# A change to a kernel

A Trainium2 kernel in raw Bass. Each change is traced through the code before it is run; then its result is given, and at the end why.

## The inputs

From the reference program:

~~~python
kernel_name = 'mk_decoder_postln_d1_seqx_r2_754a04'
~~~

The reference program's inputs, by name, type and shape:

~~~text
x: float32 [4, 2048, 512]
ctx_1024: float32 [4, 154, 512]
fside_1x16xSxS2_0: float32 [1, 16, 2048, 154]
L0_attn_Wq: float32 [512, 512]
L0_attn_Wk: float32 [512, 512]
L0_attn_fc1_w: float32 [16, 1]
L0_attn_fc1_b: float32 [16]
L0_attn_fc2_w: float32 [512, 16]
L0_attn_fc2_b: float32 [512]
L0_xattn_w_out: float32 [512, 512]
L0_ffn_W_in: float32 [512, 2048]
L0_ffn_b_in: float32 [2048]
L0_ffn_W_out: float32 [2048, 512]
L0_ffn_b_out: float32 [512]
~~~

## The kernel

This version passes the check below. Parts that the changes do not touch are left out, as marked.

~~~python
# ... lines 1 to 6 stand in the diff
BF16 = mybir.dt.bfloat16
ALU = mybir.AluOpType
ACT = mybir.ActivationFunctionType
AX = mybir.AxisListType
RMAX = bass.bass_isa.ReduceOp.max
P = 128
BATCH, SEQ, DIM = 4, 2048, 512
KEYS = 154
HEADS = 16
HD = DIM // HEADS
INNER = 16
FF = 2048
KC = DIM // P
BLK = 512
EPS = 1e-5
FC2_ROWS = 6 * (INNER + 1)
KPAD = 160
KTAIL = 32
# ... lines 25 to 32 stand in the diff
    YSCALE = 2.0 ** -8
    ZMAX = 5e17
    OVERFLOW = float(np.finfo(np.float32).max) * YSCALE ** 2
    JOBS = 2 * KC
    BF16_MAX = (2.0 - 2.0 ** -7) * 2.0 ** 127
    with ExitStack() as ctx:
# ... lines 39 to 49 stand in the diff
        fc1_wb = sb("fc1_wb", [P, INNER + 1], F32)
        fc1_bb = sb("fc1_bb", [P, INNER + 1], F32)
        fc2_f = sb("fc2_f", [FC2_ROWS, DIM], F32)
        fc2_part = sb("fc2_part", [FC2_ROWS, DIM], BF16)
        fc2_sum = sb("fc2_sum", [FC2_ROWS, DIM], F32)
# ... lines 55 to 65 stand in the diff
        part = sb("part", [P, 2, 4, 2], F32)
        o_sum = sb("o_sum", [P, 4], F32)
        pre = sb("pre", [P, 4, INNER + 1], F32)
        h_parts = sb("h_parts", [P, 4, FC2_ROWS], BF16)
        hT = sb("hT", [FC2_ROWS, BLK], BF16)
# ... lines 71 to 78 left out
        kb_stage = sb("kb_stage", [P, 4 * KEYS], F32)
# ... lines 80 to 89 left out
        consts_in = sem("consts_in")
        tables_in = sem("tables_in")
        x1_out = [sem(f"x1_out{i}") for i in range(2)]
        keys_in = sem("keys_in")
        ks_out = sem("ks_out")
        kb_out = sem("kb_out")
# ... lines 96 to 104 left out
        proj_done = sem("proj_done")
        raw_ready = sem("raw_ready")
        rope_products = sem("rope_products")
        rope_half = sem("rope_half")
        rope_ready = sem("rope_ready")
        scores_ready = sem("scores_ready")
        exp_done = sem("exp_done")
# ... lines 112 to 114 left out
        hT_ready = sem("hT_ready")
        a_ready = sem("a_ready")
        xs_ready = sem("xs_ready")
        y_ready = sem("y_ready")
# ... lines 119 to 128 left out
        PIECES = [(i, k0, min(1024, (i + 1) * P - k0)) for i in range(SEQ // P) for k0 in range(0, (i + 1) * P, 1024)]
        NPIECE = len(PIECES)
# ... lines 131 to 133 left out
        NBLOCKS = BATCH * BLOCKS
        def at(b, j, off):
            return b + (j + off) // BLOCKS, (j + off) % BLOCKS
        def inside(b, j):
            return not isinstance(b, int) or 0 <= b * BLOCKS + j < NBLOCKS
        def counts(value):
            return not isinstance(value, int) or value > 0
        def over_steps(eng, step):
            step(-1, BLOCKS - 1)
            for j in range(BLOCKS):
                step(0, j)
            with eng.Fori(1, BATCH - 1) as b:
                for j in range(BLOCKS):
                    step(b, j)
            for j in range(BLOCKS):
# ... lines 149 to 155 stand in the diff
            sp.dma_start(xc[:, 0], x_cols[0, :, 0:BLK].rearrange("(c p) t -> p c t", p=P)).then_inc(xc_in[0], 16)
            sp.dma_start(w_stage[:, 1], wq_cols.rearrange("(c p) o -> p c o", p=P)).then_inc(weights_in[1], 16)
            sp.dma_start(xc[:, 1], x_cols[0, :, BLK:2 * BLK].rearrange("(c p) t -> p c t", p=P)).then_inc(xc_in[1], 16)
            def step(b, j):
                if inside(*at(b, j, 2)) and not (isinstance(b, int) and b < 0):
                    nb, nj = at(b, j, 2)
                    sp.wait_ge(x_lo_ready, b * BLOCKS + j + 1)
                    sp.dma_start(xc[:, nj % 2], x_cols[bass.ds(nb, 1), :, nj * BLK:(nj + 1) * BLK].rearrange(
                        "b (c p) t -> p (b c) t", p=P)).then_inc(xc_in[nj % 2], 16)
                if inside(b, j):
                    n = b * BLOCKS + j if isinstance(b, int) else sp.snap(b * BLOCKS + j)
# ... lines 167 to 172 left out
        def _(pool):
            pool.memset(minus_half[:], -0.5).then_inc(consts_set, 1)
            pool.dma_start(ident_f[:], identity).then_inc(consts_in, 16)
            pool.dma_start(cos_sb[:], rope_cos.rearrange("(c p) t -> p c t", p=P)).then_inc(tables_in, 16)
            pool.dma_start(sin_sb[:], rope_sin.rearrange("(c p) t -> p c t", p=P)).then_inc(tables_in, 16)
            pool.dma_start(mask_sb[:], causal_bias).then_inc(consts_in, 16)
            pool.dma_start(fc2_f[:], fc2_stack).then_inc(consts_in, 16)
            pool.dma_start(fc2_pick[:], fc2_select).then_inc(consts_in, 16)
            pool.wait_ge(consts_set, 3)
            pool.dma_start(fc1_wb[:, 0:INNER], fc1_w.rearrange("d a -> a d").to_broadcast([P, INNER])).then_inc(consts_in, 16)
            pool.dma_start(fc1_bb[:, 0:INNER], fc1_b.rearrange("(a d) -> a d", a=1).to_broadcast([P, INNER])).then_inc(consts_in, 16)
            def root_and_store(b, j):
# ... lines 185 to 188 left out
                pool.tensor_tensor(stats[:, 3, :], var[:], minus_half[:], ALU.pow).then_inc(rstd_ready, 1)
                pool.wait_ge(x1_ready, 4 * (n + 1))
                pool.dma_start(x1_rows[bass.ds(b, 1), j * BLK:(j + 1) * BLK, :].rearrange("b (t p) d -> p (b t) d", p=P),
                               x1[:, j % 2]).then_inc(x1_out[j % 2], 16)
# ... lines 193 to 199 left out
            def split_keys(b, j):
# ... lines 201 to 204 left out
                if counts(n):
                    pool.wait_ge(ks_out, 16 * n)
                    pool.wait_ge(kb_out, 16 * n)
# ... lines 208 to 214 left out
                pool.dma_start(ks_dram[bass.ds(b, 1), :, j * 4 * KPAD:(j + 1) * 4 * KPAD].rearrange(
                    "b r k -> r (b k)"), ks16[:]).then_inc(ks_out, 16)
                pool.dma_start(kb_dram[bass.ds(b, 1), :, j * 4 * KEYS:(j + 1) * 4 * KEYS].rearrange(
                    "b r k -> r (b k)"), kb16[:]).then_inc(kb_out, 16)
                load_keys(*at(b, j, 1))
            def step(b, j):
                if isinstance(b, int) and b < 0:
# ... lines 222 to 232 stand in the diff
                if not inside(b, j):
                    return
                n = b * BLOCKS + j
                act.wait_ge(proj_done, n * JOBS + job + 1)
                if job % KC == 0 and counts(n * 2 + job // KC):
                    act.wait_ge(rope_ready, n * 2 + job // KC - 1)
                act.activation(raw[:, job // KC, job % KC, :], ps_proj[job % 2][:], ACT.Copy,
                               scale=1.0 / WSCALE).then_inc(raw_ready, 1)
            def exps(b, j, lo, hi):
                if not inside(b, j):
                    return
                for s in [s for s, piece in enumerate(PIECES) if piece[0] // 4 == j][lo:hi]:
                    i, k0, w = PIECES[s]
                    act.wait_ge(scores_ready, b * NPIECE + s + 1)
                    if i % 4 == 0 and k0 == 0 and counts(b * BLOCKS + j - 1):
                        act.wait_ge(o_ready, b * BLOCKS + j - 1)
                    if counts(b * NPIECE + s - 1):
                        act.wait_ge(exp_done, b * NPIECE + s - 1)
                    act.activation(exp_out[:, s % 2, 0:w], ps_s[s % 2][:, 0:w], ACT.Exp, scale=SCORE_SCALE,
                                   accum_out=part[:, j % 2, i % 4, k0 // 1024:k0 // 1024 + 1]).then_inc(exp_done, 1)
            def attn_relu(b, j):
                if not inside(b, j):
                    return
                n = b * BLOCKS + j
                act.wait_ge(pre_T, n + 1)
                if counts(n):
                    act.wait_ge(a_ready, 4 * n)
                act.activation(hT[:, :], ps_h16[0:FC2_ROWS, 0:BLK], ACT.Copy).then_inc(hT_ready, 1)
            def squares(b, j, t):
                if not inside(b, j):
                    return
                n = b * BLOCKS + j
                act.wait_ge(z_ready, 4 * n + t + 1)
                if counts(4 * n + t):
                    act.wait_ge(sq_ready, 4 * n + t)
                if t == 0 and counts(n):
                    act.wait_ge(var_ready, n)
                act.activation(sq_out[:], y[:, j % 2, t, :], ACT.Square,
                               accum_out=stats[:, 2, t:t + 1]).then_inc(sq_ready, 1)
            def scale_rows(b, j):
                if not inside(b, j):
                    return
                n = b * BLOCKS + j
                act.wait_ge(xr_in[j % 2], 16 * (b * 2 + j // 2 + 1))
                if counts(n):
                    act.wait_ge(y_ready, 4 * n)
                act.activation(xs[:], xr[:, j % 2], ACT.Copy, scale=YSCALE).then_inc(xs_ready, 1)
# ... lines 280 to 294 stand in the diff
            dve.memset(fc1_wb[:], 0.0).then_inc(consts_set, 1)
            dve.memset(fc1_bb[:], 1.0).then_inc(consts_set, 1)
# ... lines 297 to 304 left out
            def split(b, j):
# ... lines 306 to 308 left out
                if counts(n - 1):
                    dve.wait_ge(proj_done, (n - 1) * JOBS)
                dve.wait_ge(xc_in[j % 2], 16 * (b * 2 + j // 2 + 1))
                dve.tensor_copy(x_hi[:, j % 2], xc[:, j % 2]).then_inc(x_hi_ready, 1)
                dve.wait_ge(x_hi_ready, n + 1)
                dve.tensor_tensor(x_lo[:, j % 2], xc[:, j % 2], x_hi[:, j % 2], ALU.subtract).then_inc(x_lo_ready, 1)
            def rope_parts(b, j, m):
# ... lines 316 to 320 left out
                dve.wait_ge(raw_ready, n * JOBS + KC * (m + 1))
                if isinstance(n, int) and n == 0:
                    dve.wait_ge(tables_in, 32)
                if counts(2 * n + m):
                    dve.wait_ge(rope_ready, 2 * n + m)
                for q, (a, t) in enumerate(((x_1, cos_b), (x_2, sin_b), (x_2, cos_b), (x_1, sin_b))):
                    dve.tensor_tensor(rope_t[:, q], a, t, ALU.mult).then_inc(rope_products, 1)
            def rope_sums(b, j, m):
# ... lines 329 to 331 left out
                if m == 0:
                    dst = kT[:, :, j * BLK:(j + 1) * BLK]
                    if counts(b * NPIECE):
                        dve.wait_ge(scores_ready, b * NPIECE)
                else:
                    dst = qT[:, j % 2]
                    before, jb = at(b, j, -2)
                    if inside(before, jb):
                        dve.wait_ge(scores_ready, before * NPIECE + done_after[jb])
                dve.wait_ge(rope_products, 4 * r + 2)
                dve.tensor_tensor(dst[:, 0:2, :], rope_t[:, 0], rope_t[:, 1], ALU.subtract).then_inc(rope_half, 1)
                dve.wait_ge(rope_products, 4 * r + 4)
                dve.wait_ge(rope_half, r + 1)
                dve.tensor_tensor(dst[:, 2:4, :], rope_t[:, 2], rope_t[:, 3], ALU.add).then_inc(rope_ready, 1)
            def first_layer(b, j):
# ... lines 347 to 349 left out
                dve.wait_ge(exp_done, b * NPIECE + done_after[j])
# ... lines 351 to 376 left out
            def residual(b, j):
                if not inside(b, j):
                    return
                n = b * BLOCKS + j
                dve.wait_ge(xs_ready, n + 1)
                if counts(n):
                    dve.wait_ge(x1_ready, 4 * n)
                for t in range(4):
                    dve.wait_ge(a_ready, 4 * n + t + 1)
                    dve.scalar_tensor_tensor(out=y[:, j % 2, t, :], in0=ps_a[:], scalar=1.0,
                                             in1=xs[:, t, :], op0=ALU.mult, op1=ALU.add,
                                             accum_out=stats[:, 0, t:t + 1]).then_inc(y_ready, 1)
                    dve.wait_ge(y_ready, 4 * n + t + 1)
                    dve.tensor_scalar(stats[:, 1, t:t + 1], stats[:, 0, t:t + 1], -1.0 / DIM, None,
                                      ALU.mult).then_inc(mean_ready, 1)
                    dve.wait_ge(mean_ready, 4 * n + t + 1)
                    dve.tensor_scalar(y[:, j % 2, t, :], y[:, j % 2, t, :], stats[:, 1, t:t + 1], ZMAX,
                                      ALU.add, ALU.min).then_inc(z_half, 1)
                    dve.wait_ge(z_half, 4 * n + t + 1)
                    dve.tensor_scalar(y[:, j % 2, t, :], y[:, j % 2, t, :], -ZMAX, None,
                                      ALU.max).then_inc(z_ready, 1)
# ... lines 398 to 410 left out
            def normalise(b, j):
# ... lines 412 to 418 left out
                if counts(16 * (b * 2 + j // 2)):
                    dve.wait_ge(x1_out[j % 2], 16 * (b * 2 + j // 2))
# ... lines 421 to 426 left out
            dve.wait_ge(consts_in, 6 * 16)
# ... lines 428 to 442 left out
                dve.scalar_tensor_tensor(out=fc2_sb[:], in0=fc2_f[:], scalar=fc2_pick[:, 2:3], in1=fc2_sum[:],
                                         op0=ALU.mult, op1=ALU.add).then_inc(operands_ready, 1)
# ... lines 445 to 453 stand in the diff
                normalise(*at(b, j, -1))
                first_layer(b, j)
# ... lines 456 to 458 left out
        @block.tensor
        def _(pe):
            def project(b, j, m, o):
                if not inside(b, j):
                    return
                n = b * BLOCKS + j
                job = m * KC + o
# ... lines 466 to 469 left out
                if counts(n * JOBS + job - 1):
                    pe.wait_ge(raw_ready, n * JOBS + job - 1)
                terms = [(w, x_, c) for w, x_ in ((w_hi, x_hi), (w_lo, x_hi), (w_hi, x_lo)) for c in range(KC)]
                for s, (w, x_, c) in enumerate(terms):
# ... lines 474 to 486 stand in the diff
                        wh = min(BLK, w - h)
                        out = ps_s[s % 2][:, h:h + wh]
                        for c in range(KC):
                            if c == KC - 1 and k0 + h + wh == (i + 1) * P:
                                pe.matmul(ps_s[s % 2][:, h + wh - P:h + wh], ident_bf[:], mask_sb[:],
                                          start=False, stop=False)
                            mm = pe.matmul(out, qT[:, j % 2, c, (i % 4) * P:(i % 4 + 1) * P],
                                           kT[:, c, k0 + h:k0 + h + wh], start=(c == 0), stop=(c == KC - 1))
                    mm.then_inc(scores_ready, 1)
            def transpose_pre(b, j):
                if not inside(b, j):
                    return
                n = b * BLOCKS + j
                pe.wait_ge(pre_step, 9 * (n + 1))
                if counts(n):
                    pe.wait_ge(hT_ready, n)
                for t in range(4):
                    mm = pe.transpose(ps_h16[0:FC2_ROWS, t * P:(t + 1) * P], h_parts[:, t, :], ident_bf[:])
                mm.then_inc(pre_T, 1)
            def second_layer(b, j, t):
                if not inside(b, j):
                    return
                n = b * BLOCKS + j
                pe.wait_ge(hT_ready, n + 1)
                if isinstance(n, int) and n == 0 and t == 0:
                    pe.wait_ge(operands_ready, 9)
                if counts(4 * n + t):
                    pe.wait_ge(y_ready, 4 * n + t)
                pe.matmul(ps_a[:], hT[:, t * P:(t + 1) * P], fc2_sb[:], start=True, stop=True).then_inc(a_ready, 1)
# ... lines 516 to 533 stand in the diff
        def sb(name, shape, dt):
            return ctx.enter_context(nc.sbuf_tensor(name, shape, dt))
        def sem(name):
            return ctx.enter_context(nc.semaphore(name))
        def pair(name):
# ... lines 539 to 559 stand in the diff
        comb = sb("comb", [P, 2, 2, P], F32)
        comb_hi = sb("comb_hi", [P, 2, 2, P], F16)
        comb_lo = sb("comb_lo", [P, 2, 2, P], F16)
        combT = sb("combT", [P, 2, 2, KC, BLK], F16)
# ... lines 564 to 574 left out
        ps_m = [ctx.enter_context(nc.psum_tensor(f"ps_m{i}", [P, 512], F32)) for i in range(2)]
        ps_l = [ctx.enter_context(nc.psum_tensor(f"ps_l{i}", [P, 512], F32)) for i in range(2)]
        ps_o = [ctx.enter_context(nc.psum_tensor(f"ps_o{i}", [P, 512], F32)) for i in range(2)]
# ... lines 578 to 584 stand in the diff
        wo_in = sem("wo_in")
        half_set = sem("half_set")
# ... lines 587 to 592 left out
        bt_in = [sem(f"bt_in{g}") for g in range(GROUPS)]
# ... lines 594 to 602 left out
        exp_done = sem("exp_done2")
# ... lines 604 to 612 left out
        y_ready = sem("y_ready2")
        bn_ready = sem("bn_ready")
        mv_ready = sem("mv_ready")
        vare_ready = sem("vare_ready")
        rstd_ready = sem("rstd_ready2")
# ... lines 618 to 624 stand in the diff
        def inside(n, i):
            return not isinstance(n, int) or 0 <= 4 * n + i < QUARTERS
# ... lines 627 to 647 left out
        def first(n):
            return isinstance(n, int) and n == 0
# ... lines 650 to 652 left out
        def _(sp):
# ... lines 654 to 673 left out
                                       stack[:, t % 2].rearrange("p h d -> p (h d)")).then_inc(st_in[t % 2], 16)
            def load_x1(s, b, t):
# ... lines 676 to 681 stand in the diff
                sp.dma_start(x1t[:, t % 2], x1_rows[b].rearrange("(s t p) d -> s t p d", t=4, p=P)[
                    bass.ds(s, 1), t].rearrange("s p d -> p (s d)")).then_inc(x1_in[t % 2], 16)
            def load_residual(s, b, t):
# ... lines 685 to 687 left out
                if not (isinstance(s, int) and tile < 2):
                    sp.wait_ge(y_ready, tile - 1)
                sp.dma_start(xres[:, t % 2], x1_rows[b].rearrange("(n p) d -> n p d", p=P)[
                    bass.ds(4 * s + t, 1)].rearrange("n p d -> p (n d)")).then_inc(xres_in[t % 2], 16)
            def load_bias(s, g):
                sp.dma_start(bt_main[:, g], bias_main[4 * g:4 * g + 4].rearrange("h k (s t) -> k h s t", t=BLK)[
                    :, :, bass.ds(s, 1), :].rearrange("k h s t -> k h (s t)")).then_inc(bt_in[g], 16)
                sp.dma_start(bt_tail[:, g], bias_tail[g].rearrange("k (s t) -> k s t", t=BLK)[
                    :, bass.ds(s, 1), :].rearrange("k s t -> k (s t)")).then_inc(bt_in[g], 16)
            def load_kb(b, e):
                sp.dma_start(kb[:, e], kb_dram[b]).then_inc(kb_in[e], 16)
            def load_ks(b, e):
                rows = ks_dram[b].rearrange("r (h k) -> r h k", h=HEADS)
                sp.dma_start(ks[0:3 * HD, e], rows[0:3 * HD]).then_inc(ks_in[e], 16)
                sp.dma_start(ks[3 * HD:STACK, e], rows[3 * HD:STACK]).then_inc(ks_in[e], 16)
# ... lines 703 to 723 stand in the diff
                    load_x1(*span_at(s, b, i, 7))
                if n < 0:
                    return
                load_residual(*span_at(s, b, i, -6))
                if isinstance(s, int) and n == 0 and i < 2:
                    load_bias(0, 2 + i)
                if isinstance(s, int) and n == 0 and i == 2:
                    w_chunks = w_out.rearrange("(c p) n -> p c n", p=P)
# ... lines 732 to 735 left out
                if i == 0 and not (isinstance(s, int) and n >= UNITS - 2):
                    sp.wait_ge(mx_done, 32 * (n + 1))
                    load_kb((b + 2) % BATCH, b % 2)
# ... lines 739 to 752 left out
        def _(pool):
            pool.memset(minus_half[:], -0.5).then_inc(half_set, 1)
            def load_rows(s, t):
                pool.dma_start(b_rows[:, t], bias_rows.rearrange("h (s t p) k -> t p h s k", t=4, p=P)[
                    t, :, :, bass.ds(s, 1), :].rearrange("p h s k -> p h (s k)")).then_inc(rows_in[t], 16)
# ... lines 758 to 782 left out
            def finish(s, b, t):
# ... lines 784 to 791 left out
                pool.tensor_tensor(spacer[:], minus_half[:], minus_half[:], ALU.mult)
                pool.tensor_scalar(x2t[:, e], y[:, e], mv[:, e, 0:1], rstd[:, e:e + 1],
                                   ALU.subtract, ALU.mult).then_inc(x2_ready, 1)
# ... lines 795 to 802 stand in the diff
                combined_low(*span_at(s, b, i, -2))
                reciprocal_root(*span_at(s, b, i, -7))
                finish(*span_at(s, b, i, -7))
                low_half(*span_at(s, b, i, 6))
                if isinstance(s, int) and not 0 <= n < 4 * (UNITS // BATCH - 1):
                    pass
                elif b == 2:
                    pool.wait_ge(mx_done, 8 * (4 * (n + 1) + i + 1))
                    load_rows(s + 1, i)
            over_spans(pool, quarter)
            pool.wait_ge(amax_set, QUARTERS + 1)
            pool.dma_start(amax_x, amax_run[:]).then_inc(amax_out, 16)
# ... lines 815 to 818 left out
        def _(act):
# ... lines 820 to 837 left out
            def weights(n, g, k):
# ... lines 839 to 844 left out
                act.activation(pT[:, g % 2, k, :], logit[:, (g + k) % 4], ACT.Exp, scale=SCALE).then_inc(exp_done, 1)
# ... lines 846 to 872 left out
        @block.vector
        def _(dve):
            def maximum(nu, t, k):
# ... lines 876 to 881 left out
                dve.tensor_reduce(stack[:, t % 2, 2 * k:2 * k + 2, 3 * HD], ps_m[k % 2][:, 0:2 * KEYS].rearrange(
                    "p (h k) -> p h k", h=2), AX.X, ALU.max, negate=True).then_inc(mx_ready, 1)
            def add_bias(n, g, k):
                if not inside(n, g):
# ... lines 886 to 891 stand in the diff
                    dve.wait_ge(exp_done, at - 3)
                bias = bt_tail[:, g] if k == 0 else bt_main[:, g, k - 1]
                dve.tensor_tensor(logit[:, (g + k) % 4], ps_l[(5 * g + k) % 2][:], bias, ALU.add).then_inc(biased, 1)
            def normalise(nu, g, c):
# ... lines 896 to 898 left out
                o = ps_o[c][:, 0:8 * VW].rearrange("p (a w) -> p a w", w=VW)
# ... lines 900 to 909 left out
            def residual(nu, t):
                if not inside(nu, t):
                    return
                tile = 4 * nu + t
                s = t % 2
                dve.wait_ge(w_done, tile + 1)
                dve.wait_ge(xres_in[s], 16 * (2 * nu + t // 2 + 1))
                if not (isinstance(tile, int) and tile < 2):
                    dve.wait_ge(x2_ready, tile - 1)
                dve.scalar_tensor_tensor(out=y[:, s], in0=ps_w[:], scalar=1.0 / WSCALE, in1=xres[:, s],
                                         op0=ALU.mult, op1=ALU.add).then_inc(y_ready, 1)
                dve.wait_ge(y_ready, tile + 1)
                dve.bn_stats(bn[:, s], y[:, s]).then_inc(bn_ready, 1)
                dve.wait_ge(bn_ready, tile + 1)
                dve.memset(bn_spacer[:], 0.0)
                dve.bn_aggr(mv[:, s], bn[:, s]).then_inc(mv_ready, 1)
                dve.wait_ge(mv_ready, tile + 1)
                if not (isinstance(tile, int) and tile < 2):
                    dve.wait_ge(rstd_ready, tile - 1)
                dve.tensor_scalar(vare[:, s:s + 1], mv[:, s, 1:2], EPS, None, ALU.add).then_inc(vare_ready, 1)
            dve.wait_ge(consts_in, 16)
# ... lines 931 to 980 left out
        def _(pe):
            def max_pair(nu, t, eu, k):
# ... lines 983 to 985 left out
                if k == 0:
                    pe.wait_ge(qT_in[t % 2], 16 * (2 * nu + t // 2 + 1))
                    pe.wait_ge(kb_in[eu], 16 * (nu // 2 + 1))
                    pe.wait_ge(rows_in[t], 16 * (nu // 4 + 1))
                if not (isinstance(tile, int) and 8 * tile + k < 2):
                    pe.wait_ge(mx_ready, 8 * tile + k - 1)
                out = ps_m[k % 2][:, 0:2 * KEYS]
                pe.matmul(out, q_heads[:, t % 2, (k // 2) * P:(k // 2 + 1) * P],
                          kb[:, eu, 2 * k * KEYS:(2 * k + 2) * KEYS], start=True, stop=False)
                pe.matmul(out, ident_h[:], b_rows[:, t, 2 * k:2 * k + 2, :],
                          start=False, stop=True).then_inc(mx_done, 1)
            def logits(n, e, g, k):
# ... lines 998 to 1003 stand in the diff
                    pe.wait_ge(ks_in[e], 32 * (n // 2 + 1))
                if not (isinstance(at, int) and at < 2):
# ... lines 1006 to 1015 left out
            def values(nu, g, eu, t, part):
# ... lines 1017 to 1020 left out
                if part == 0 and t % 2 == 0:
                    pe.wait_ge(exp_done, 5 * (4 * nu + g + 1))
# ... lines 1023 to 1048 left out
            def project(nu, t, eu, c):
# ... lines 1050 to 1052 left out
                if c == 0:
                    pe.wait_ge(ct_ready, 4 * (nu + 1))
                    if first(tile):
                        pe.wait_ge(wo_ready, 4)
                    if not first(tile):
                        pe.wait_ge(y_ready, tile)
                for a, w in ((0, wo_hi), (1, wo_hi), (0, wo_lo)):
                    mm = pe.matmul(ps_w[:], combT[:, eu, a, c, t * P:(t + 1) * P], w[:, c, :],
                                   start=(c == 0 and a == 0 and w is wo_hi), stop=(c == KC - 1 and w is wo_lo))
# ... lines 1062 to 1069 stand in the diff
                for k in range(8):
                    max_pair(*at(n, i, 5), (e + (i + 5) // 4) % 2, k)
# ... lines 1072 to 1080 left out
def feed_forward_stage(nc, x2_rows, amax_x, w_in_rows, b_in, w_out_rows, b_out, identity, hidden, resid, out):
    NBLK = BATCH * SEQ // BLK
# ... lines 1083 to 1088 left out
    with ExitStack() as outer:
        def keep(name, shape, dt):
            return outer.enter_context(nc.sbuf_tensor(name, shape, dt))
# ... lines 1092 to 1097 left out
        hT_in = [outer.enter_context(nc.semaphore(f"hT_in{g}")) for g in range(FG)]
        with ExitStack() as ctx:
            def sb(name, shape, dt):
                return ctx.enter_context(nc.sbuf_tensor(name, shape, dt))
            def sem(name):
                return ctx.enter_context(nc.semaphore(name))
# ... lines 1104 to 1123 left out
            x_hi = sb("x_hi3", [P, 2, 4, DIM], F16)
            x_lo = sb("x_lo3", [P, 2, 4, DIM], F16)
# ... lines 1126 to 1131 left out
            consts_in = sem("consts_in3")
# ... lines 1133 to 1159 left out
            block = ctx.enter_context(nc.Block())
            @block.sync
            def _(sp):
# ... lines 1163 to 1169 left out
                sp.dma_start(ident_f[:], identity).then_inc(consts_in, 16)
                sp.dma_start(ax[:], amax_x).then_inc(ax_in, 16)
                sp.dma_start(b_in_sb[:], b_in).then_inc(consts_in, 16)
# ... lines 1173 to 1239 left out
            def _(act):
# ... lines 1241 to 1248 left out
                act.wait_ge(consts_in, 32)
# ... lines 1250 to 1272 left out
            def _(dve):
                dve.memset(amax_run[:], 0.0).then_inc(h_run, 1)
                dve.wait_ge(consts_in, 32)
# ... lines 1276 to 1303 left out
                def split(n, e):
# ... lines 1305 to 1315 left out
                    dve.tensor_scalar(x_hi[:, e], x_int[:], ROUND, None, ALU.subtract).then_inc(x_hi_ready, 1)
# ... lines 1317 to 1419 left out
        with ExitStack() as ctx:
            def sb(name, shape, dt):
                return ctx.enter_context(nc.sbuf_tensor(name, shape, dt))
            def sem(name):
                return ctx.enter_context(nc.semaphore(name))
# ... lines 1425 to 1428 left out
            minus_half = sb("minus_half4", [P, 1], F32)
# ... lines 1430 to 1451 left out
            y_ready = sem("y_ready4")
# ... lines 1453 to 1458 left out
            block = ctx.enter_context(nc.Block())
            @block.sync
            def _(sp):
# ... lines 1462 to 1466 left out
                def load_row(n, t):
                    if not (isinstance(n, int) and n == 0 and t < 2):
                        sp.wait_ge(y_ready, 4 * n + t - 1)
# ... lines 1470 to 1481 left out
            def _(pool):
                pool.memset(minus_half[:], -0.5).then_inc(half_set, 1)
                pool.wait_ge(half_set, 1)
                def root(n, t):
                    s = t % 2
                    pool.wait_ge(vare_ready, 4 * n + t + 1)
                    pool.tensor_tensor(rstd[:, s:s + 1], vare[:, s:s + 1], minus_half[:], ALU.pow).then_inc(rstd_ready, 1)
# ... lines 1489 to 1534 left out
            def _(dve):
# ... lines 1536 to 1561 left out
                def residual(n, t):
                    tile = 4 * n + t
                    s = t % 2
                    dve.wait_ge(o_done, tile + 1)
                    dve.wait_ge(xrb_in[s], 16 * (2 * n + t // 2 + 1))
                    if not (isinstance(n, int) and tile < 2):
                        dve.wait_ge(out_ready, tile - 1)
                    dve.scalar_tensor_tensor(out=y[:, s], in0=ps[t][:], scalar=o_scale[:], in1=xrb[:, s],
                                             op0=ALU.mult, op1=ALU.add).then_inc(y_ready, 1)
                    dve.wait_ge(y_ready, tile + 1)
                    dve.bn_stats(bn[:, s], y[:, s]).then_inc(bn_ready, 1)
                    dve.wait_ge(bn_ready, tile + 1)
                    dve.memset(bn_spacer[:], 0.0)
                    dve.bn_aggr(mv[:, s], bn[:, s]).then_inc(mv_ready, 1)
                    dve.wait_ge(mv_ready, tile + 1)
                    dve.tensor_scalar(vare[:, s:s + 1], mv[:, s, 1:2], EPS, None, ALU.add).then_inc(vare_ready, 1)
# ... lines 1578 to 1606 left out
            def _(pe):
                def blk(n, e):
                    for t in range(4):
                        if not (isinstance(n, int) and n == 0):
                            pe.wait_ge(y_ready, 4 * n + t - 3)
# ... lines 1612 to 1625 left out
def build(nc, x_rows, x_cols, wq_cols, wk_cols, fc1_w, fc1_b, fc2_stack, fc2_select, rope_cos, rope_sin, causal_bias,
          identity, key_stack, key_blocks, v_main, v_tail, bias_rows, bias_main, bias_tail, w_out,
          w_in_rows, b_in, w_out_rows, b_out, out):
    x1_rows = nc.dram_tensor("x1_rows", (BATCH, SEQ, DIM), F32).ap()
    x2_rows = nc.dram_tensor("x2_rows", (BATCH, SEQ, DIM), F32).ap()
    ks_dram = nc.dram_tensor("ks_dram", (BATCH, STACK, HEADS * KPAD), F16).ap()
    kb_dram = nc.dram_tensor("kb_dram", (BATCH, P, HEADS * KEYS), F16).ap()
# ... lines 1633 to 1642 stand in the diff
    angle = inv_freq[:, None] * np.arange(SEQ, dtype=np.float32)[None, :]
    return np.cos(angle).astype(np.dtype("bfloat16")), np.sin(angle).astype(np.dtype("bfloat16"))
def host_arrays(**inputs):
# ... lines 1646 to 1649 left out
    ctxk = arr["ctx_1024"].reshape(BATCH, KEYS, HEADS, HD)
    by_dim = ctxk.transpose(0, 3, 2, 1)
    key_stack = np.zeros((BATCH, STACK, HEADS, KPAD), np.float32)
    for r in range(3):
        key_stack[:, r * HD:(r + 1) * HD, :, :KEYS] = by_dim
    key_stack[:, 3 * HD, :, :KEYS] = 1.0
    key_blocks = np.zeros((BATCH, 4, HD, GROUPS, 4, KEYS), np.float32)
    v_main = np.ones((BATCH, P, HEADS, VW), np.float32)
    v_main[:, :, :, :HD] = ctxk[:, :P]
    v_tail = np.zeros((BATCH, 4, KTAIL, GROUPS, 4, VW), np.float32)
    bias_tail = np.full((GROUPS, 4, KTAIL, SEQ), -1e30, np.float32)
# ... lines 1661 to 1666 left out
    out = dict(
        key_stack=key_stack.reshape(BATCH, STACK, HEADS * KPAD),
        key_blocks=key_blocks.reshape(BATCH, P, HEADS * KEYS),
        v_main=v_main,
        v_tail=v_tail.reshape(BATCH, P, GROUPS, 4 * VW),
        bias_rows=bias,
        bias_main=bias[:, :, :P].transpose(0, 2, 1),
        bias_tail=bias_tail.reshape(GROUPS, P, SEQ),
        w_out=arr["L0_xattn_w_out"],
# ... lines 1676 to 1679 left out
        x_rows=arr["x"],
        x_cols=arr["x"].transpose(0, 2, 1),
        wq_cols=arr["L0_attn_Wq"].T,
        wk_cols=arr["L0_attn_Wk"].T,
        fc1_w=arr["L0_attn_fc1_w"],
        fc1_b=arr["L0_attn_fc1_b"],
        fc2_stack=np.tile(np.concatenate([arr["L0_attn_fc2_w"].T, arr["L0_attn_fc2_b"][None]]), (6, 1)),
        fc2_select=np.repeat(np.eye(3, dtype=np.float32)[[0, 1, 2, 0, 1, 0]], INNER + 1, axis=0),
        rope_cos=cos,
        rope_sin=sin,
        causal_bias=np.where(k > q, np.float32(-1e30), np.float32(0.0)).astype(np.dtype("bfloat16")),
        identity=np.eye(P, dtype=np.float32),
# ... lines 1692 to 1707 left out
~~~

## The check

Each version is built for the chip and then run in the instruction-level simulator with its race detector on. The run must end, and the outputs must be finite and agree with the reference within bounds. A version can fail by a data race, a semaphore race, a deadlock, NaN or inf, wrong values, a read of memory that it has not written, or a refusal by the build. The simulator fills memory that was never written with NaN and refuses most reads of bytes that still belong to an earlier tile. The race detector takes semaphore waits and drains, with what follows from them, as order. Queue order serves between TensorE's matmuls and transposes, except in the row-tile case below; on another engine it does not order a compute instruction's write after an earlier compute instruction's read, whatever the distance. It also counts as data races, when nothing orders them, two engines on one PSUM bank and 32-partition quadrant, reads included; two matmuls from different row tiles of one tiling mode into one bank and quadrant; and two Pool instructions in which different Q7 cores both read or both write the same 16 partitions, the cores being counted from each operand's start partition. A wait on an engine's compute instruction covers its earlier compute instructions. Most reads of SBUF or PSUM bytes last written under another tensor's name are refused, padding included.

## Change 1, to the kernel above

~~~diff
--- before.py
+++ after.py
@@ -1,6 +1,7 @@
 import numpy as np
 import concourse.bass as bass
 from concourse import mybir
+from collections import namedtuple
 from contextlib import ExitStack
 F32 = mybir.dt.float32
 F16 = mybir.dt.float16
@@ -25,8 +26,11 @@
 GROUPS = HEADS // 4
 VW = HD + 1
 STACK = 3 * HD + 1
+SelfAttentionDone = namedtuple("SelfAttentionDone", "x1_out ks_out kb_out proj_done raw_ready rope_ready exp_done "
+                               "hT_ready y_ready scores_ready a_ready blocks jobs pieces")
 def self_attention_stage(nc, x_rows, x_cols, wq_cols, wk_cols, fc1_w, fc1_b, fc2_stack, fc2_select,
-                         rope_cos, rope_sin, causal_bias, identity, key_stack, key_blocks, ks_dram, kb_dram, x1_rows):
+                         rope_cos, rope_sin, causal_bias, identity, key_stack, key_blocks, ks_dram, kb_dram, x1_rows, bias_rows, b_rows, rows_in,
+                         block, sems):
     BLOCKS = SEQ // BLK
     SCORE_SCALE = float(DIM) ** -0.5
     WSCALE = 64.0
@@ -39,11 +43,16 @@
         def sb(name, shape, dt):
             return ctx.enter_context(nc.sbuf_tensor(name, shape, dt))
         def sem(name):
-            return ctx.enter_context(nc.semaphore(name))
+            return sems.enter_context(nc.semaphore(name))
         w_hi = sb("w_hi", [P, 2, KC, DIM], F16)
         w_lo = sb("w_lo", [P, 2, KC, DIM], F16)
         cos_sb = sb("cos_sb", [P, 2, SEQ], BF16)
         sin_sb = sb("sin_sb", [P, 2, SEQ], BF16)
+        xc = sb("xc", [P, 2, KC, BLK], F32)
+        x_hi = sb("x_hi", [P, 2, KC, BLK], F16)
+        x_lo = sb("x_lo", [P, 2, KC, BLK], F16)
+        raw = sb("raw", [P, 2, KC, BLK], BF16)
+        rope_t = sb("rope_t", [P, 4, 2, BLK], BF16)
         mask_sb = sb("mask_sb", [P, P], BF16)
         ident_bf = sb("ident_bf", [P, P], BF16)
         ident_f = sb("ident_f", [P, P], F32)
@@ -55,11 +64,6 @@
         fc2_pick = sb("fc2_pick", [FC2_ROWS, 3], F32)
         fc2_sb = sb("fc2_sb", [FC2_ROWS, DIM], BF16)
         minus_half = sb("minus_half", [P, 4], F32)
-        xc = sb("xc", [P, 2, KC, BLK], F32)
-        x_hi = sb("x_hi", [P, 2, KC, BLK], F16)
-        x_lo = sb("x_lo", [P, 2, KC, BLK], F16)
-        raw = sb("raw", [P, 2, KC, BLK], BF16)
-        rope_t = sb("rope_t", [P, 4, 2, BLK], BF16)
         kT = sb("kT", [P, KC, SEQ], BF16)
         qT = sb("qT", [P, 2, KC, BLK], BF16)
         exp_out = sb("exp_out", [P, 2, 1024], BF16)
@@ -149,7 +153,6 @@
                 step(BATCH - 1, j)
             step(BATCH, 0)
         x_row_blocks = x_rows.rearrange("b (j t p) d -> (b j) p t d", t=4, p=P)
-        block = ctx.enter_context(nc.Block())
         @block.sync
         def _(sp):
             sp.dma_start(w_stage[:, 0], wk_cols.rearrange("(c p) o -> p c o", p=P)).then_inc(weights_in[0], 16)
@@ -222,11 +225,10 @@
                     load_keys(0, 0)
                 root_and_store(*at(b, j, -1))
                 split_keys(b, j)
+                if isinstance(b, int) and b == BATCH - 1:
+                    pool.dma_start(b_rows[:, j], bias_rows[:, j * P:(j + 1) * P, :].rearrange("h p k -> p h k")).then_inc(
+                        rows_in[j], 16)
             over_steps(pool, step)
-            for s in range(2):
-                pool.wait_ge(x1_out[s], 16 * NBLOCKS // 2)
-            pool.wait_ge(ks_out, 16 * NBLOCKS)
-            pool.wait_ge(kb_out, 16 * NBLOCKS)
         @block.scalar
         def _(act):
             def evacuate(b, j, job):
@@ -280,15 +282,18 @@
             def step(b, j):
                 for o in range(KC):
                     evacuate(*at(b, j, 1), o)
-                    if o > 0:
-                        squares(*at(b, j, -1), o - 1)
-                exps(b, j, 0, 2)
+                    if o == 0:
+                        attn_relu(*at(b, j, -1))
+                    if o > 1:
+                        squares(*at(b, j, -1), o - 2)
+                exps(b, j, 0, 1)
+                squares(*at(b, j, -1), 2)
+                exps(b, j, 1, 3)
                 squares(*at(b, j, -1), 3)
-                exps(b, j, 2, NPIECE)
+                exps(b, j, 3, NPIECE)
                 for o in range(KC):
                     evacuate(*at(b, j, 1), KC + o)
                 scale_rows(b, j)
-                attn_relu(b, j)
             over_steps(act, step)
         @block.vector
         def _(dve):
@@ -445,9 +450,9 @@
             def step(b, j):
                 if isinstance(b, int) and b == 0 and j == 0:
                     split_second_layer()
-                residual(*at(b, j, -1))
                 if inside(*at(b, j, 2)) and not (isinstance(b, int) and b < 0 and j < BLOCKS - 1):
                     split(*at(b, j, 2))
+                residual(*at(b, j, -1))
                 rope_parts(*at(b, j, 1), 0)
                 variance(*at(b, j, -1))
                 rope_sums(*at(b, j, 1), 0)
@@ -474,13 +479,12 @@
                     mm = pe.matmul(ps_proj[job % 2][:], w[:, m, c, o * P:(o + 1) * P], x_[:, j % 2, c, :],
                                    start=(s == 0), stop=(s == len(terms) - 1))
                 mm.then_inc(proj_done, 1)
-            def scores(b, j):
-                if not inside(b, j):
-                    return
-                pe.wait_ge(rope_ready, 2 * (b * BLOCKS + j + 1))
-                for s, (i, k0, w) in enumerate(PIECES):
-                    if i // 4 != j:
-                        continue
+            def scores(b, j, lo, hi):
+                if not inside(b, j):
+                    return
+                if lo == 0:
+                    pe.wait_ge(rope_ready, 2 * (b * BLOCKS + j + 1))
+                for s, (i, k0, w) in [(s, piece) for s, piece in enumerate(PIECES) if piece[0] // 4 == j][lo:hi]:
                     if counts(b * NPIECE + s - 1):
                         pe.wait_ge(exp_done, b * NPIECE + s - 1)
                     for h in range(0, w, BLK):
@@ -516,18 +520,27 @@
             def step(b, j):
                 for o in range(KC):
                     project(*at(b, j, 1), 0, o)
-                    second_layer(*at(b, j, -1), o)
+                    if o == 0:
+                        transpose_pre(*at(b, j, -1))
+                    else:
+                        second_layer(*at(b, j, -1), o - 1)
                 if isinstance(b, int) and b * BLOCKS + j == 0:
                     pe.wait_ge(consts_in, 6 * 16)
                     pe.wait_ge(operands_ready, 1)
-                scores(b, j)
+                scores(b, j, 0, 1)
+                second_layer(*at(b, j, -1), 3)
+                scores(b, j, 1, NPIECE)
                 for o in range(KC):
                     project(*at(b, j, 1), 1, o)
-                transpose_pre(b, j)
             over_steps(pe, step)
+    return SelfAttentionDone(x1_out=x1_out, ks_out=ks_out, kb_out=kb_out, proj_done=proj_done, raw_ready=raw_ready,
+                             rope_ready=rope_ready, exp_done=exp_done, hT_ready=hT_ready, y_ready=y_ready,
+                             scores_ready=scores_ready, a_ready=a_ready, blocks=NBLOCKS, jobs=NBLOCKS * JOBS,
+                             pieces=BATCH * NPIECE)
 def cross_attention_stage(nc, x1_rows, ks_dram, kb_dram, v_main, v_tail, bias_rows, bias_main, bias_tail,
-                          w_out, identity, x2_rows, amax_x):
+                          w_out, identity, x2_rows, amax_x, b_rows, rows_in, block, done):
     UNITS = BATCH * SEQ // BLK
+    BLOCKS = SEQ // BLK
     SCALE = float(HD) ** -0.5
     WSCALE = 64.0
     with ExitStack() as ctx:
@@ -539,21 +552,20 @@
             return [sem(f"{name}{i}") for i in range(2)]
         ident_f = sb("ident_f2", [P, P], F32)
         ident_h = sb("ident_h", [P, P], F16)
-        wo_hi = sb("wo_hi", [P, KC, DIM], F16)
-        wo_lo = sb("wo_lo", [P, KC, DIM], F16)
-        minus_half = sb("minus_half2", [P, 1], F32)
         kb = sb("kb", [P, 2, HEADS * KEYS], F16)
         ks = sb("ks", [STACK, 2, HEADS, KPAD], F16)
-        vm = sb("vm", [P, 2, HEADS, VW], F32)
-        vt = sb("vt", [P, 2, GROUPS, 4 * VW], F32)
-        bt_main = sb("bt_main", [P, GROUPS, 4, BLK], F32)
-        bt_tail = sb("bt_tail", [P, GROUPS, BLK], F32)
-        b_rows = sb("b_rows", [P, 4, HEADS, KEYS], F16)
         x1t = sb("x1t", [P, 2, DIM], F32)
         stack = sb("stack", [P, 2, HEADS, P], F16)
         q16 = sb("q16", [P, 2, DIM], F16)
         q_heads = sb("q_heads", [P, 2, DIM], F16)
         qs = sb("qs", [P, 2, HEADS, BLK], F16)
+        wo_hi = sb("wo_hi", [P, KC, DIM], F16)
+        wo_lo = sb("wo_lo", [P, KC, DIM], F16)
+        minus_half = sb("minus_half2", [P, 1], F32)
+        vm = sb("vm", [P, 2, HEADS, VW], F32)
+        vt = sb("vt", [P, 2, GROUPS, 4 * VW], F32)
+        bt_main = sb("bt_main", [P, GROUPS, 4, BLK], F32)
+        bt_tail = sb("bt_tail", [P, GROUPS, BLK], F32)
         logit = sb("logit", [P, 4, BLK], F32)
         pT = sb("pT", [P, 2, 5, BLK], F32)
         rsum = sb("rsum", [P, 2, 2, 4], F32)
@@ -578,7 +590,6 @@
         ps_w = ctx.enter_context(nc.psum_tensor("ps_w", [P, 512], F32))
         ps_t = ctx.enter_context(nc.psum_tensor("ps_t", [P, 512], F32))
         ps_t16 = ps_t[:, :].bitcast(F16)
-        rows_in = [sem(f"rows_in{t}") for t in range(4)]
         x2_out = pair("x2_out")
         amax_out = sem("amax_out")
         consts_in = sem("consts_in2")
@@ -618,7 +629,6 @@
         x2_ready = sem("x2_ready")
         amax_part = sem("amax_part")
         amax_set = sem("amax_set")
-        block = ctx.enter_context(nc.Block())
         QUARTERS = 4 * UNITS
         def at(n, i, off):
             return n + (i + off) // 4, (i + off) % 4
@@ -676,6 +686,7 @@
                 if not inside(4 * s + b, t):
                     return
                 tile = 4 * (4 * s + b) + t
+                sp.wait_ge(done.x1_out[s % 2], 16 * (2 * b + s // 2 + 1))
                 if not (isinstance(s, int) and tile < 2):
                     sp.wait_ge(high_ready, tile - 1)
                     sp.wait_ge(low_ready, tile - 1)
@@ -703,21 +714,29 @@
             def load_v(b, e):
                 sp.dma_start(vm[:, e], v_main[b]).then_inc(v_in[e], 16)
                 sp.dma_start(vt[:, e], v_tail[b]).then_inc(v_in[e], 16)
+            sp.wait_ge(done.proj_done, done.jobs)
+            sp.wait_ge(done.rope_ready, 2 * done.blocks)
             sp.dma_start(ident_f[:], identity).then_inc(consts_in, 16)
             load_x1(0, 0, 0)
+            sp.wait_ge(done.kb_out, 16 * BLOCKS)
             load_kb(0, 0)
             load_x1(0, 0, 1)
+            sp.wait_ge(done.ks_out, 16 * BLOCKS)
             load_ks(0, 0)
-            load_kb(1, 1)
-            load_x1(0, 0, 2)
-            load_bias(0, 0)
-            load_x1(0, 0, 3)
-            load_v(0, 0)
-            load_bias(0, 1)
             def quarter(s, b, i):
                 n = 4 * s + b
                 if 4 * n + i == -7:
                     sp.wait_ge(ident_ready, 2)
+                if 4 * n + i == -4:
+                    for j in range(2):
+                        sp.wait_ge(done.x1_out[j], 16 * done.blocks // 2)
+                    sp.wait_ge(done.ks_out, 16 * done.blocks)
+                    sp.wait_ge(done.kb_out, 16 * done.blocks)
+                    load_bias(0, 0)
+                    load_v(0, 0)
+                if 4 * n + i == -3:
+                    load_bias(0, 1)
+                    load_kb(1, 1)
                 turn_heads(*span_at(s, b, i, 6))
                 turn_stack(*span_at(s, b, i, 4))
                 if 4 * n + i >= -3:
@@ -795,8 +814,6 @@
                 pool.wait_ge(x2_ready, tile + 1)
                 pool.dma_start(x2_rows[b].rearrange("(s t p) d -> s t p d", t=4, p=P)[
                     bass.ds(s, 1), t].rearrange("s p d -> p (s d)"), x2t[:, e]).then_inc(x2_out[e], 16)
-            for t in range(4):
-                load_rows(0, t)
             pool.wait_ge(half_set, 1)
             def quarter(s, b, i):
                 n = 4 * s + b
@@ -886,6 +903,11 @@
                     return
                 at = 20 * n + 5 * g + k
                 dve.wait_ge(lg_done, at + 1)
+                if first(n) and g == 0 and k == 0:
+                    for j in range(2):
+                        dve.wait_ge(done.x1_out[j], 16 * done.blocks // 2)
+                    dve.wait_ge(done.ks_out, 16 * done.blocks)
+                    dve.wait_ge(done.kb_out, 16 * done.blocks)
                 if k == 0:
                     dve.wait_ge(bt_in[g], 32 * (n // 4 + 1))
                 if not (isinstance(at, int) and at < 4):
@@ -998,6 +1020,10 @@
                 if not inside(n, g):
                     return
                 at = 20 * n + 5 * g + k
+                if first(n) and g == 0 and k == 0:
+                    pe.wait_ge(done.exp_done, done.pieces)
+                    pe.wait_ge(done.y_ready, 4 * done.blocks)
+                    pe.wait_ge(done.hT_ready, done.blocks)
                 if g == 0 and k == 0:
                     pe.wait_ge(st_in[0], 32 * (n + 1))
                     pe.wait_ge(st_in[1], 32 * (n + 1))
@@ -1062,8 +1088,8 @@
                 if c == KC - 1:
                     mm.then_inc(w_done, 1)
             PROJECT_AT = (1, 3, 5, 7)
-            pe.wait_ge(consts_in, 16)
             pe.wait_ge(ident_ready, 1)
+            pe.wait_ge(done.raw_ready, done.jobs)
             def quarter(n, i, e):
                 group = (*at(n, i, -1), (e + (i - 1) // 4) % 2)
                 tile = (*at(n, i, -6), (e + (i - 6) // 4) % 2)
@@ -1633,10 +1659,14 @@
     amax_x = nc.dram_tensor("amax_x", (P, 1), F32).ap()
     hidden = nc.dram_tensor("hidden", (BATCH * SEQ // BLK, 4, P, 4, BLK), F32).ap()
     resid = nc.dram_tensor("resid", (BATCH * SEQ // BLK, P, 4, DIM), F32).ap()
-    self_attention_stage(nc, x_rows, x_cols, wq_cols, wk_cols, fc1_w, fc1_b, fc2_stack, fc2_select, rope_cos, rope_sin,
-                         causal_bias, identity, key_stack, key_blocks, ks_dram, kb_dram, x1_rows)
-    cross_attention_stage(nc, x1_rows, ks_dram, kb_dram, v_main, v_tail, bias_rows, bias_main, bias_tail, w_out,
-                          identity, x2_rows, amax_x)
+    with nc.Block() as block, ExitStack() as sems:
+        rows_in = [sems.enter_context(nc.semaphore(f"rows_in{t}")) for t in range(4)]
+        b_rows = sems.enter_context(nc.sbuf_tensor("b_rows", [P, 4, HEADS, KEYS], F16, side="right"))
+        done = self_attention_stage(nc, x_rows, x_cols, wq_cols, wk_cols, fc1_w, fc1_b, fc2_stack, fc2_select, rope_cos,
+                                    rope_sin, causal_bias, identity, key_stack, key_blocks, ks_dram, kb_dram, x1_rows,
+                                    bias_rows, b_rows, rows_in, block, sems)
+        cross_attention_stage(nc, x1_rows, ks_dram, kb_dram, v_main, v_tail, bias_rows, bias_main, bias_tail, w_out,
+                              identity, x2_rows, amax_x, b_rows, rows_in, block, done)
     feed_forward_stage(nc, x2_rows, amax_x, w_in_rows, b_in, w_out_rows, b_out, identity, hidden, resid, out)
 def rope_tables():
     inv_freq = np.float32(32.0) ** (-np.arange(0, DIM, 2, dtype=np.float32) / np.float32(DIM))
~~~

### Trace

1. The diff, in order.
- Imports and `SelfAttentionDone`: a host-side tuple of semaphores and counts.
- Self-attention signature: takes `b_rows`, `rows_in`, `block`, `sems`. Its semaphores move to `sems`.
- SBUF order: `xc`, `x_hi`, `x_lo`, `raw`, `rope_t` move up beside the weights and rope tables.
- Its own Block goes. Pool loads `b_rows[:, j]` in the last batch, and its final waits on `x1_out`, `ks_out`, `kb_out` go.
- Scalar: `attn_relu` and `squares` shift later. Vector: `split` goes ahead of `residual`. Tensor: `scores` takes `lo, hi`, while `transpose_pre` and `second_layer` shift.
- Cross-attention: `kb`, `ks`, `x1t`, `stack`, `q16`, `q_heads`, `qs` come first in SBUF. `b_rows` and `rows_in` come from outside.
- `load_x1` waits on `done.x1_out`. The SP prologue shrinks, and some loads move to quarters -4 and -3. Pool's first `load_rows` calls go.
- Vector and Tensor gain waits on `done`. `build` opens one Block for both stages.

2. Attention reorder on Tensor and Scalar. For block n, `transpose_pre` now runs in step n+1 after `project(..., 0, 0)`. `attn_relu` waits `pre_T` at n+1 after evacuating job 0, and that job comes from the same project call. Tensor then does project 1 and `second_layer(0)`, which waits `hT_ready` n+1. Project 2 waits for the evacuation of job 0, already issued before `attn_relu`. No circle here. The hT overwrite waits `a_ready` 4n, which the previous step has issued. Closed.

3. `second_layer(..., 3)` comes after `scores(b, j, 0, 1)`. Scalar issues `exps(0,1)`, `squares(2)`, `exps(1,3)`, `squares(3)`. `squares(2)` needs `residual` of row 2, whose `a_ready` comes from the call at o=3. Row 3 needs only the first score piece issued ahead of it. For n=0 that piece waits `exp_done` only if `counts(-1)`, so it does not wait. Closed.

4. Vector's `split` before `residual`. At step n it works on block n+2 and waits `proj_done` for (n+2-1)*8, the jobs of blocks up to n. Those were projected one step earlier. Their later evacuations need `rope_ready` values that Vector has already produced in step n-1. Closed.

5. Does Pool's cross-stage `memset(minus_half)` strike live bytes? Sizes before it: 512 + 256 + 9856 + 10240 + 4096 + 8192 + 2048 + 2048 + 32768 + 4096 + 4096 = 78208. That lies in `rope_t`, from 73728 to 81920. Pool's last `root_and_store`, with n=15, waits `x1_ready` 64. That covers Vector's earlier rope operations, so the write is ordered after them.

6. SP's first cross-stage writes, `ident_f`, `x1t`, `kb`, `ks`, lie below 24960 bytes, over weights and tables. SP waits `proj_done` at `done.jobs` = 128 and `rope_ready` at 32, so the readers have finished. `kb_out` at 64 and `ks_out` at 64 cover batch 0, and Pool waits for each earlier store before the next. `load_bias(0, 0)` and `load_v(0, 0)` reach higher bytes and come after both `x1_out` semaphores, `ks_out` and `kb_out` are full.

7. `done.x1_out[s % 2]`: is `s` a loop register there, which a Python list could not take as an index? SP's `quarter` has unguarded tests `if 4 * n + i >= -3` and `if n < 0`, which would also need plain numbers. SP's loop over the quarters is left out, but both tests already stand in the version that passes, so `s` is likely a plain number there. For plain numbers the count fits: block (b, s) is store number 2*b + s//2 + 1 on parity s%2.

8. Now the x1 loads, by hand. The old prologue issued `load_x1(0, 0, 0)`, then tiles 1, 2 and 3, before any quarter ran. The new one issues only tiles 0 and 1. The removed lines include `load_x1(0, 0, 2)` and `load_x1(0, 0, 3)`. Are they reissued from a quarter?
- The quarter -4 block holds waits, `load_bias(0, 0)` and `load_v(0, 0)`.
- The quarter -3 block holds `load_bias(0, 1)` and `load_kb(1, 1)`.
- The only other call is `load_x1(*span_at(s, b, i, 7))`, still under `if 4 * n + i >= -3:`.

9. Trips of that guarded call:
- Quarter -7 would give tile 0, -6 tile 1, -5 tile 2, -4 tile 3. All are blocked by the guard.
- Quarter -3 (n=-1, i=1) gives tile 4, and -2 gives tile 5. A middle trip, quarter 20, gives tile 27. Quarter 56 gives tile 63, and beyond it `inside` returns.

The line after the call is `if n < 0: return`, so hidden text below it cannot run in quarters -5 or -4. Tiles 2 and 3 are loaded by nobody.

10. The consequence for the counts. `x1t` has two slots. Tile 0 takes `x1_in[0]` to 16 and tile 1 takes `x1_in[1]` to 16. Tile 4 in `load_x1` waits `high_ready` at tile - 1 = 3, and the same for `low_ready`. The third half-split is that of tile 2. Its consumer lines are left out, but its slot-0 data would be the second arrival on `x1_in[0]`, count 32, by the counting used in `xres_in` and `qT_in`. That count could come only from the tile 4 load, which itself waits for tile 2's split. SP and the splitting engines then stand on each other.

11. Could SP pass anyway? Before reaching quarter -3 it also runs `turn_heads` at offset 6 and `turn_stack` at offset 4, which reach tile 2 and tile 0 at quarter -4. Tile 2's turn needs the same missing input, so SP may stop there already. No other printed line raises `x1_in`. The circle does not depend on schedule.

12. Remaining places, briefly. `b_rows` is loaded on Pool in four DMAs, each on its own `rows_in`, and `max_pair` waits 16. Tensor waits `raw_ready` 128 before its quarters, and logits add `exp_done`, `y_ready` and `hT_ready`. The PSUM bank order of the self stage is left out.

13. Forecast. The lost loads of x1 tiles 2 and 3 are certain on every schedule and stop the cross-attention pipeline near its start. Less likely alternatives are a build error from indexing a list with `s % 2`, or wrong values if the hidden consumer did not wait on `x1_in`. A hang is expected first.

Verdict before the run: it deadlocks (chance of passing: 5 in 100).

### Result

The version deadlocked.

~~~text
DeadlockException: Deadlock detected!
simulate(): machine quiescent with 5 timeline(s) still parked — deadlock:
  Core 0: SP waits for ACT, ACT waits for SP.
  The program has branches, so an instruction said to be still to come may never run.
  Core 0: SP is stuck at I-5147 (EventSemaphore, just before kernel.py:671): q16_ready (Sem170) is 2 and must be >= 3. ACT I-7171 (Activation, kernel.py:845) would add 1, but comes 1 instruction after I-7170, where ACT is stuck; 29 more instructions would add to it.
  Core 0: ACT is stuck at I-7170 (EventSemaphore, just before kernel.py:845): x1_in0 (Sem156) is 16 and must be >= 32. SP I-5166 (DMACopy, kernel.py:693) would add 16, but comes 12 instructions after I-5147, where SP is stuck; 29 more instructions would add to it.
  Core 0: DVE is stuck at I-8183 (EventSemaphore, just before kernel.py:899): mx_done (Sem175) is 16 and must be >= 17. PE I-10652 (Matmult, kernel.py:1017) would add 1, but comes 3 instructions after I-10649, where PE is stuck; 239 more instructions would add to it.
  Core 0: PE is stuck at I-10649 (EventSemaphore, just before kernel.py:1015): qT_in0 (Sem173) is 16 and must be >= 32. SP I-5148 (DmaTransposeAnt, kernel.py:671) would add 16, but comes 1 instruction after I-5147, where SP is stuck; 30 more instructions would add to it.
  Core 0: PL is stuck at I-6166 (EventSemaphore, just before kernel.py:784): q16_ready (Sem170) is 2 and must be >= 3. ACT I-7171 (Activation, kernel.py:845) would add 1, but comes 1 instruction after I-7170, where ACT is stuck; 29 more instructions would add to it.
~~~

## Trying a fix

Steps 8 to 10 found it: ACT's x1_in0 stays at 16 against 32 because nothing loads tile 2; SP, at q16_ready 2 against 3, is turning that tile. Lowering the guard to -5 supplies tiles 2 and 3 in the loop's own order, keeping the prologue short.

~~~diff
--- before.py
+++ after.py
@@ -740,5 +740,5 @@
                 turn_heads(*span_at(s, b, i, 6))
                 turn_stack(*span_at(s, b, i, 4))
-                if 4 * n + i >= -3:
+                if 4 * n + i >= -5:
                     load_x1(*span_at(s, b, i, 7))
                 if n < 0:
~~~

Quarter -5 loads tile 2 and quarter -4 tile 3, each before the quarter that turns it. Their waits ask high_ready and low_ready for 1 and 2, which rest on tiles 0 and 1, already loaded. Tiles 0 and 1 are not loaded twice, and no space is added. The main risk is a race between the two stages' overlapping SBUF or PSUM in left-out lines, which the early stop could have hidden; a pass is still the likelier outcome. Chance of passing: 77 in 100.

The patched version passed the check.

The run confirms that with tiles 2 and 3 issued the program ends, and that no fault behind the deadlock shows in the simulator; the patched version was not run on a chip. The patch cures the fault and adds no wait beyond those that `load_x1` itself makes. Unlike the old prologue, it does not issue these two tiles ahead of the first turns; restoring the two prologue calls would be another way, which was not run. That `high_ready` and `low_ready` rest on tiles 0 and 1 alone is likely: their producers are left out.

## Why change 1 failed

The rule comes from the code's waits and the message: a wait fed only by an instruction behind it in the circle never ends. Before the change the prologue issued the first four tiles itself, so the guard's first trip continued where it stopped. A chip would hang too (not run), because the program holds no other increment that could reach these waits.

The trace in hindsight. The forecast was right. Steps 8 and 9 decided it by comparing the removed prologue calls with the guarded call, trip by trip.

Step 10 relied on left-out consumer lines for the count of 32; the message confirms it. Step 11 also rested on the unseen body of `turn_heads`, and SP did stop there, before reaching the tile 4 load named in step 10.

The doubt in step 7 about `done.x1_out[s % 2]` is settled: this version built, and the patched version keeps the line. Step 13's alternative of wrong values did not occur.

Step 4 has one slip that does not touch its conclusion: the evacuations of block n wait for `rope_ready` of at most 2n, which block n-1 brings and Vector produces in step n-2, not n-1.

To carry over. When a change removes prologue loads of a software pipeline and leaves a guarded call to issue the rest, list the tile index of each trip from the guard's first value. Check that no tile falls between the prologue and that trip.
